# A change to a kernel

A Trainium2 kernel in raw Bass. Each change is traced through the code before it is run; then its result is given, and at the end why.

## The inputs

From the reference program:

~~~python
kernel_name = 'mk_decoder_postln_d2_seqx_r4_c6d460'
~~~

The reference program's inputs, by name, type and shape:

~~~text
x: float32 [4, 512, 512]
ctx_1024: float32 [4, 512, 256]
L0_attn_q_w: float32 [512, 512]
L0_attn_q_b: float32 [512]
L0_attn_k_w: float32 [512, 512]
L0_attn_k_b: float32 [512]
L0_attn_v_w: float32 [512, 512]
L0_attn_v_b: float32 [512]
L0_attn_o_w: float32 [512, 512]
L0_attn_o_b: float32 [512]
L0_xattn_in_proj_w: float32 [512, 256]
L0_xattn_conv_w: float32 [512, 1, 4]
L0_xattn_conv_b: float32 [512]
L0_xattn_x_proj_w: float32 [48, 512]
L0_xattn_dt_proj_w: float32 [512, 16]
L0_xattn_dt_proj_b: float32 [512]
L0_xattn_A_log: float32 [512, 16]
L0_xattn_D: float32 [512]
L0_ffn_w_fc: float32 [1280, 512]
L0_ffn_w_proj: float32 [512, 1280]
L1_attn_weight_qkv: float32 [768, 512]
L1_attn_weight_proj: float32 [512, 512]
L1_xattn_Wq: float32 [512, 2048]
L1_xattn_Wk: float32 [256, 2048]
L1_xattn_Wv: float32 [256, 2048]
L1_xattn_Wo: float32 [2048, 512]
L1_xattn_gq: float32 [128]
L1_xattn_gk: float32 [128]
L1_ffn_lut: float32 [16]
L1_ffn_gate_idx: int32 [1376, 512]
L1_ffn_up_idx: int32 [1376, 512]
L1_ffn_down_idx: int32 [512, 1376]
~~~

## The kernel

This version passes the check below. Parts that the changes do not touch are left out, as marked.

~~~python
from contextlib import ExitStack
import numpy as np
import concourse.bass as bass
from concourse import mybir
F32 = mybir.dt.float32
I32 = mybir.dt.int32
U32 = mybir.dt.uint32
ALU = mybir.AluOpType
ACT = mybir.ActivationFunctionType
AX = mybir.AxisListType
P = 128
B, S, D = 4, 512, 512
KD = D // P
NT = S // P
CTX = 256
KC = CTX // P
H0 = 16
HD = D // H0
DI, NST, DTR, KW = 512, 16, 16, 4
KI = DI // P
# ... lines 21 to 36 left out
START = 1
STORED0 = 16
def after(c, per, k):
    return c * per + k
# ... lines 41 to 52 left out
def build(nc, io, stages=5):
# ... lines 54 to 57 left out
    with ExitStack() as ctx:
# ... lines 59 to 62 left out
        bank = [ctx.enter_context(nc.psum_tensor(f"bank{i}", [P, 512], F32)) for i in range(8)]
        sb = Space(nc, 16512)
        ident = sb("ident", [P, P])
        ones = sb("ones", [P, P])
# ... lines 67 to 69 left out
        xc = sb("xc", [P, 2, NT, D])
        xT = sb("xT", [P, KD, S])
        xo = sb("xo", [P, NT, D])
# ... lines 73 to 82 left out
        ln_sum = sem("ln_sum")
# ... lines 84 to 89 left out
        a_full = sem("a_full")
        a_done = sem("a_done")
        v_full = sem("v_full")
# ... lines 93 to 98 left out
        list4(*[("x", k) for k in range(KD)], *[("k", 0, t) for t in range(NT)], *[("v", 0, t) for t in range(NT)],
              ("q", 0), ("kT", 0))
        for hh in range(XH):
# ... lines 102 to 106 left out
                list4(*[("v", hh // 4 + 1, t) for t in range(NT)])
            if hh + 1 < XH:
                list4(("kT", hh + 1))
            list4(*[("pT", hh, k) for k in range(NT)])
            if hh % 4 == 2 and hh // 4 < 3:
# ... lines 112 to 117 stand in the diff
        L0 = [16 * n for n in (16, 2, 2, 5, 2)]
        def x_count(n, i):
            return 16 * (n * B // 2 + i + 1)
        def hold(eng):
            eng.sem_inc(passed, 1)
        def ln_first(dve, T, k, free, psum, x, scalar=None):
            dve.wait_ge(ln_out, START + free)
            if scalar is None:
                dve.tensor_tensor(rsum[:, k, :], psum, x, ALU.add).then_inc(ln_sum, 1)
            else:
                dve.scalar_tensor_tensor(rsum[:, k, :], psum, scalar, x, ALU.mult, ALU.add)\
                    .then_inc(ln_sum, 1)
            dve.wait_ge(ln_sum, START + T + 1)
            dve.bn_stats(st6[:, k, 0:6], rsum[:, k, :]).then_inc(ln_stats, 1)
            dve.wait_ge(ln_stats, START + T + 1)
            hold(dve)
            dve.bn_aggr(mv[:, k, :], st6[:, k, 0:6]).then_inc(ln_moments, 1)
        def ln_pool(pool, T, k):
            pool.wait_ge(ln_moments, START + T + 1)
            hold(pool)
            pool.tensor_scalar(rstd[:, k, 1:2], mv[:, k, 1:2], LN_EPS, None, ALU.add).then_inc(ln_eps, 1)
            pool.wait_ge(ln_eps, START + T + 1)
            pool.tensor_tensor(rstd[:, k, 0:1], rstd[:, k, 1:2], mhalf[:, 0:1], ALU.pow).then_inc(ln_rstd, 1)
        def ln_last(dve, T, k, dst):
            dve.wait_ge(ln_rstd, START + T + 1)
            dve.tensor_scalar(dst, rsum[:, k, :], mv[:, k, 0:1], rstd[:, k, 0:1],
                              ALU.subtract, ALU.mult).then_inc(ln_out, 1)
        s1 = Space(nc, shared_end)
        wq = s1("wq", [P, KD, D]); wk = s1("wk", [P, KD, D])
        wv = s1("wv", [P, KD, D]); wo = s1("wo", [P, KD, D])
        w_in = s1("w_in", [P, KC, DI])
        w_xp = s1("w_xp", [P, KI, DTR + 2 * NST])
        w_dt = s1("w_dt", [DTR, DI])
        qb = s1("qb", [P, KD]); qbn = s1("qbn", [P, KD])
        rows = s1("rows", [1, 3, D])
        cw = s1("cw", [P, KI, KW]); cb = s1("cb", [P, KI])
        dtb = s1("dtb", [P, KI]); Dc = s1("Dc", [P, KI])
        A = s1("A", [P, KI, NST])
        ctxT = s1("ctxT", [P, KC, S])
        xpad = s1("xpad", [P, KI, S + KW - 1])
# ... lines 158 to 164 stand in the diff
        va = s1("va", [P, NT, 4, P + 2])
        kvb = s1("kvb", [P, 4, P]); ksb = s1("ksb", [P, 4, H0])
        zr = s1("zr", [H0, S])
        er = s1("er", [P, 2, 2, S])
        attnT = xT
        e_t = yacc
        x1 = xo
# ... lines 172 to 174 left out
        xdbl_full = sem("xdbl_full"); xdbl_copied = sem("xdbl_copied"); xdbl_stored = sem("xdbl_stored")
        b_loaded = [sem("b_loaded0"), sem("b_loaded1")]
        sp_e = sem("sp_e"); sp_l = sem("sp_l"); sp_d = sem("sp_d"); sp_s = sem("sp_s")
        sp_a = sem("sp_a"); dt_ready = sem("dt_ready"); du_ready = sem("du_ready")
        neg_ready = sem("neg_ready"); qk_ready = sem("qk_ready"); v_ready = sem("v_ready")
        kv_ready = sem("kv_ready")
        z_full = sem("z_full"); z_eps = sem("z_eps"); z_ready = sem("z_ready")
        rz_ready = sem("rz_ready"); attn_ready = sem("attn_ready")
        dA_ready = sem("dA_ready"); dBu_ready = sem("dBu_ready")
        scanned = sem("scanned"); hC_ready = sem("hC_ready"); y_part = sem("y_part"); y_added = sem("y_added")
        silu_ready = sem("silu_ready"); y_sum = sem("y_sum"); y_gated = sem("y_gated")
        NU = (NST // 2) * KI
        NA1, NV1 = 28, 16
        s2 = Space(nc, shared_end)
        w1 = s2("w1", [P, KD, F0]); w2 = s2("w2", [P, KF0, D])
        am = s2("am", [P, 2, 4])
        hT = s2("hT", [P, KF0, S]); hr = s2("hr", [P, 2, S])
# ... lines 192 to 257 left out
        def _(sp):
# ... lines 259 to 279 left out
            for n, name in enumerate(("k_b", "v_b", "o_b")):
                sp.dma_start(rows[:, n, :], io[name].rearrange("(a d) -> a d", a=1)).then_inc(stage_loaded[0], 16)
            sp.dma_start(cw[:], io["conv_w"].rearrange("(k p) n -> p k n", p=P)).then_inc(stage_loaded[0], 16)
            sp.dma_start(A[:], io["A_log"].rearrange("(k p) n -> p k n", p=P)).then_inc(stage_loaded[0], 16)
            with sp.Fori(0, B // 2) as i:
                for p in range(2):
                    c = 2 * i + p
                    sp.wait_ge(ln_sum, START + after(c, 8, 0))
# ... lines 288 to 291 left out
                    sp.wait_ge(xdbl_copied, START + c + 1)
                    sp.dma_start(bc_dram[bass.ds(c, 1), :, :, :].rearrange("a e n s -> (a e n) s"),
                                 xdbl[DTR:DTR + 2 * NST, :]).then_inc(xdbl_stored, 16)
                    sp.wait_ge(xdbl_stored, START + 16 * (c + 1))
                    hold(sp)
                    for q in range(NST // 2):
                        sp.wait_ge(hC_ready, START + after(c, NU, max(0, (q - 1) * KI)))
# ... lines 299 to 342 left out
        @block.tensor
        def _(pe):
            def group(dst, pairs, inc=None):
                for k, (l, r) in enumerate(pairs):
                    m = pe.matmul(dst, l, r, start=(k == 0), stop=(k == len(pairs) - 1))
# ... lines 348 to 355 stand in the diff
                pe.wait_ge(loaded, START + count)
                for k in range(KD):
                    d = a_bank(n, c, k0 + k)
                    for t in range(NT):
                        m = pe.transpose(d[:, t * P:(t + 1) * P], src[:, t, k * P:(k + 1) * P], ident[:, :])
                    m.then_inc(a_full, 1)
# ... lines 362 to 365 left out
            with pe.Fori(0, B // 2) as i:
                for p in range(2):
                    c = 2 * i + p
                    pe.wait_ge(ctx_loaded, START + 16 * (c + 1))
                    for et in range(KI):
                        d = a_bank(0, c, et)
# ... lines 372 to 418 stand in the diff
                group(bank[6][:, 0:2], [(ones[:, :], am[:, 0, 0:2])], abs_all)
                pe.wait_ge(tern, START + 2)
                with pe.Fori(0, B // 2) as i:
                    for p in range(2):
                        c = 2 * i + p
                        turn(1, c, 0, xc[:, p], x_loaded[p], x_count(1, i))
                        a_ready(1, c, 3)
                        for f in range(KF0):
                            d = a_bank(1, c, 4 + f)
                            group(d[:, :], [(w1[:, k, f * P:(f + 1) * P], xT[:, k, :]) for k in range(KD)], a_full)
                        pe.wait_ge(h_ready, START + after(c, KF0, KF0))
                        pe.wait_ge(ln_sum, START + T0[1] + after(c, 4, 0))
                        for t in range(NT):
                            group(bank[4 + t][:, :], [(hT[:, f, t * P:(t + 1) * P], w2[:, f, :]) for f in range(KF0)], v_full)
            if stages >= 3:
                pe.wait_ge(stage_loaded[2], START + L0[2])
                with pe.Fori(0, B // 2) as i:
                    for p in range(2):
                        c = 2 * i + p
                        turn(2, c, 0, xc[:, p], x_loaded[p], x_count(2, i))
                        a_ready(2, c, 3)
                        for b in range(B):
                            for n in range(2):
                                d = a_bank(2, c, 4 + 2 * b + n)
                                group(d[:, 0:QKV // 2], [(xT[:, k, b * P:(b + 1) * P], wqkv[:, k, n * QKV // 2:(n + 1) * QKV // 2])
                                                         for k in range(KD)], a_full)
                        pe.wait_ge(ln_sum, START + T0[2] + after(c, 4, 0))
                        for b in range(B):
# ... lines 447 to 451 left out
                            m.then_inc(a_full, 1)
                            a_ready(2, c, 12 + b)
                            group(bank[4 + b][:, :], [(at3T[:, k, b * P:(b + 1) * P], wpr[:, k, :]) for k in range(KD)], v_full)
            if stages >= 4:
                pe.wait_ge(stage_loaded[3], START + L0[3])
                with pe.Fori(0, B // 2) as i:
                    for p in range(2):
                        c = 2 * i + p
                        def bank4(*name):
                            k = TILES4[name]
                            pe.wait_ge(a_done, START + A0[3] + after(c, PER_A[3], max(0, k - 2)))
# ... lines 463 to 476 left out
                        def turn_keys(hh):
# ... lines 478 to 481 left out
                            m.then_inc(a_full, 1)
# ... lines 483 to 493 left out
                        def turn_weights(hh):
                            pe.wait_ge(p_ready, START + after(c, 4 * XH, 4 * hh + 4))
                            for k in range(NT):
# ... lines 497 to 499 left out
                                m.then_inc(a_full, 1)
# ... lines 501 to 506 left out
                        for k in range(KD):
# ... lines 508 to 510 left out
                            m.then_inc(a_full, 1)
# ... lines 512 to 534 left out
                        pe.wait_ge(ln_sum, START + T0[3] + after(c, 4, 0))
                        for hh in range(XH):
                            pe.wait_ge(wo_loaded[hh % 2], START + 16 * after(c, XH // 2, hh // 2 + 1))
                            for t in range(NT):
                                m = pe.matmul(bank[4 + t][:, :], oT[:, hh, t * P:(t + 1) * P], woh[:, hh % 2, :],
                                              start=(hh == 0), stop=(hh == XH - 1))
                                if hh == XH - 1:
                                    m.then_inc(v_full, 1)
                                elif t == NT - 1:
                                    m.then_inc(wo_used, 1)
            if stages >= 5:
                pe.wait_ge(stage_loaded[4], START + L0[4])
                with pe.Fori(0, B // 2) as i:
                    for p in range(2):
                        c = 2 * i + p
                        turn(4, c, 0, xc[:, p], x_loaded[p], x_count(4, i))
                        a_ready(4, c, 3)
                        for f, f0, fw in tiles(F1):
                            d = a_bank(4, c, 4 + f)
                            group(d[0:fw, :], [(wg[:, k, f0:f0 + fw], xT[:, k, :]) for k in range(KD)], a_full)
                            pe.wait_ge(h5_ready, START + after(c, KF1, max(0, f - 1)))
                            pe.wait_ge(ln_sum, START + T0[4] + after(c, 4, 0))
                            group(bank[6 + f % 2][0:fw, :], [(wu[:, k, f0:f0 + fw], xT[:, k, :]) for k in range(KD)], v_full)
                        pe.wait_ge(h5_ready, START + after(c, KF1, KF1))
                        pe.wait_ge(down_loaded, START + 32)
                        for t in range(NT):
                            pe.wait_ge(ln_sum, START + T0[4] + after(c, 4, max(0, t - 1)))
                            group(bank[4 + t % 2][:, :], [(h5[0:fw, f, t * P:(t + 1) * P], wdn[0:fw, f, :])
                                                          for f, _, fw in tiles(F1)], v_full)
        @block.scalar
# ... lines 565 to 571 stand in the diff
            act.activation(A[:, :, :], A[:, :, :], ACT.Exp).then_inc(A_exp, 1)
            act.wait_ge(pads_set, START + 3)
            act.wait_ge(A_neg, START + 2)
            with act.Fori(0, B // 2) as i:
                for p in range(2):
# ... lines 577 to 581 left out
                    act.wait_ge(ln_sum, START + after(c, 8, 0))
                    for k in range(KD):
                        d = filled(0, c, 4 + k)
                        bring(xT[:, k, :], d[:, :])
                    def exp_relu(j, k, bias, minus):
                        d = filled(0, c, k)
                        act.wait_ge(qk_ready, START + after(c, 8, max(0, j - 1)))
                        act.activation(er[:, j % 2, 0, :], d[:, :], ACT.Relu, scale=-1.0, bias=minus).then_inc(neg_ready, 1)
                        act.activation(er[:, j % 2, 1, :], d[:, :], ACT.Relu, bias=bias)
                        act.wait_ge(neg_ready, START + after(c, 8, j + 1))
                        act.activation(er[:, j % 2, 0, :], er[:, j % 2, 0, :], ACT.Exp, scale=-1.0).then_inc(a_done, 1)
                    for et in range(KI):
                        act.wait_ge(conv_done, START + after(c, KI, et + 1))
# ... lines 595 to 601 stand in the diff
                        act.activation(e_t[:, et, :], d[:, :], ACT.Abs, bias=dtb[:, et:et + 1]).then_inc(a_done, 1)
                    for et in range(KI):
                        act.wait_ge(a_done, START + A0[0] + after(c, PER_A[0], 8 + et + 1))
                        act.activation(e_t[:, et, :], e_t[:, et, :], ACT.Exp, scale=-1.0).then_inc(sp_e, 1)
                    for et in range(KI):
                        act.wait_ge(sp_e, START + after(c, KI, et + 1))
                        act.activation(du[:, et, :], e_t[:, et, :], ACT.Ln, bias=1.0).then_inc(sp_l, 1)
                    for q in range(NST // 2):
                        for et in range(KI):
                            U = q * KI + et
                            if q == 0:
                                act.wait_ge(dt_ready, START + after(c, KI, et + 1))
                            act.wait_ge(scanned, START + after(c, NU, max(0, U - 1)))
# ... lines 615 to 618 left out
                            if U < 8:
                                if U < KD:
                                    exp_relu(U, 12 + U, qb[:, U:U + 1], qbn[:, U:U + 1])
                                else:
                                    exp_relu(U, 12 + U, 0.0, 0.0)
# ... lines 624 to 630 stand in the diff
                                    bring(er[:, g // 2, g % 2, :], d[:, :])
                    for et in range(KI):
                        act.wait_ge(ln_out, START + after(c, 8, 4))
                        act.activation(xT[:, et, :], x1[:, et, :], ACT.Silu).then_inc(silu_ready, 1)
            if stages >= 2:
                act.wait_ge(ln_sum, START + after(B, 8, -4))
# ... lines 637 to 639 left out
                with act.Fori(0, B // 2) as i:
                    for p in range(2):
                        c = 2 * i + p
                        for k in range(KD):
                            d = filled(1, c, k)
                            bring(xT[:, k, :], d[:, :])
                        for f in range(KF0):
                            d = filled(1, c, 4 + f)
                            act.wait_ge(h_ready, START + after(c, KF0, max(0, f - 1)))
                            act.activation(hr[:, f % 2, :], d[:, :], ACT.Relu, scale=am[:, 1, 0:1]).then_inc(a_done, 1)
            if stages >= 3:
                act.wait_ge(stage_loaded[2], START + L0[2])
                with act.Fori(0, B // 2) as i:
                    for p in range(2):
                        c = 2 * i + p
                        for k in range(KD):
                            d = filled(2, c, k)
                            bring(xT[:, k, :], d[:, :])
# ... lines 658 to 670 left out
                        act.wait_ge(ln_sum, START + T0[2] + after(c, 4, 0))
# ... lines 672 to 683 left out
            if stages >= 4:
                act.wait_ge(stage_loaded[3], START + L0[3])
                act.wait_ge(g2_ready, START + 1)
                with act.Fori(0, B // 2) as i:
                    for p in range(2):
                        c = 2 * i + p
                        def got(*name):
                            k = TILES4[name]
                            act.wait_ge(a_full, START + A0[3] + after(c, PER_A[3], k + 1))
# ... lines 693 to 732 left out
            if stages >= 5:
                act.wait_ge(a_done, START + A0[4])
# ... lines 735 to 743 left out
                with act.Fori(0, B // 2) as i:
                    for p in range(2):
# ... lines 746 to 749 left out
                        for f, f0, fw in tiles(F1):
                            d = filled(4, c, 4 + f)
                            act.wait_ge(h5_ready, START + after(c, KF1, max(0, f - 1)))
                            act.activation(sg[0:fw, f % 2, :], d[0:fw, :], ACT.Silu).then_inc(a_done, 1)
        @block.vector
        def _(dve):
            def norms(n, c, psum_of, x_of, dst_of, k0, v0, scalar=None, between=()):
                def first(t):
                    dve.wait_ge(v_full, START + V0[n] + after(c, PER_V[n], v0 + t + 1))
                    ln_first(dve, T0[n] + after(c, PER_T[n], k0 + t), t % 2, T0[n] + after(c, PER_T[n], max(0, k0 + t - 1)), psum_of(t), x_of(t), scalar)
                def last(t):
                    ln_last(dve, T0[n] + after(c, PER_T[n], k0 + t), t % 2, dst_of(t))
                first(0)
                for step in between:
                    step()
                for t in range(1, NT):
                    first(t)
                    last(t - 1)
                last(NT - 1)
            dve.memset(mhalf[:, :], -0.5)
            dve.memset(ones[:, :], 1.0).then_inc(ones_set, 1)
            dve.memset(xpad[:, :, 0:KW - 1], 0.0).then_inc(pads_set, 1)
            dve.memset(dA[:, :, :, 0:1], 0.0).then_inc(pads_set, 1)
            dve.memset(va[:, :, :, P:P + 2], 1.0).then_inc(pads_set, 1)
            dve.wait_ge(A_exp, START + 1)
            dve.tensor_scalar(A[:, :, :], A[:, :, :], -1.0, None, ALU.mult).then_inc(A_neg, 1)
            dve.tensor_scalar(qbn[:, :], qb[:, :], -1.0, None, ALU.mult).then_inc(A_neg, 1)
            dve.wait_ge(consts_in, START + 48)
            with dve.Fori(0, B // 2) as i:
                for p in range(2):
                    c = 2 * i + p
                    for et in range(KI):
                        cv = h[:, et // 2, et % 2, :]
                        dve.wait_ge(a_done, START + A0[0] + after(c, PER_A[0], et + 1))
                        dve.wait_ge(y_part, START + after(c, NU, 0))
                        dve.tensor_scalar(cv, xpad[:, et, KW - 1:KW - 1 + S], cw[:, et, KW - 1:KW], None, ALU.mult)\
                            .then_inc(conv_step, 1)
                        for j in range(KW - 2, -1, -1):
                            dve.wait_ge(conv_step, START + after(c, 3 * KI, 3 * et + KW - 1 - j))
                            dve.scalar_tensor_tensor(cv, xpad[:, et, j:j + S], cw[:, et, j:j + 1], cv, ALU.mult, ALU.add)\
# ... lines 790 to 800 stand in the diff
                        dve.wait_ge(dBu_ready, START + after(c, NU, U + 1))
                        hf = h[:, s, :, :].rearrange("p n s -> p (n s)")
                        dve.tensor_tensor_scan(hf, dA[:, s, :, :].rearrange("p n s -> p (n s)"), hf, 0.0,
                                               ALU.mult, ALU.add).then_inc(scanned, 1)
                        if et == 0:
# ... lines 806 to 818 stand in the diff
                            j = U - 1
# ... lines 820 to 859 stand in the diff
                    dve.tensor_reduce(am[:, 0, n:n + 1], w[:, :, :].rearrange("p k n -> p (k n)"), AX.X, ALU.add,
                                      apply_absolute_value=True).then_inc(abs_sum, 1)
                dve.wait_ge(abs_all, START + 1)
                dve.tensor_scalar(am[:, 1, 0:2], bank[6][:, 0:2], 1.0 / (D * F0), 1e-5, ALU.mult, ALU.max).then_inc(thr_set, 1)
                dve.wait_ge(thr_set, START + 1)
                dve.tensor_scalar(am[:, 1, 2:4], am[:, 1, 0:2], 0.7, None, ALU.mult).then_inc(thr_set, 1)
                dve.wait_ge(thr_set, START + 2)
                dve.tensor_scalar(am[:, 0, 2:4], am[:, 1, 2:4], -1.0, None, ALU.mult).then_inc(thr_set, 1)
# ... lines 868 to 876 left out
                with dve.Fori(0, B // 2) as i:
                    for p in range(2):
                        c = 2 * i + p
                        for f in range(KF0):
                            dve.wait_ge(a_done, START + A0[1] + after(c, PER_A[1], 4 + f + 1))
                            dve.tensor_tensor(hT[:, f, :], hr[:, f % 2, :], hr[:, f % 2, :], ALU.mult).then_inc(h_ready, 1)
                        dve.wait_ge(stored, STORED0 + 16 * B + 16 * c)
                        norms(1, c, lambda t: bank[4 + t][:, :], lambda t: xc[:, p, t, :], lambda t: xo[:, t, :], 0, 0,
                              scalar=am[:, 1, 1:2])
            if stages >= 3:
                dve.wait_ge(stage_loaded[2], START + L0[2])
                with dve.Fori(0, B // 2) as i:
                    for p in range(2):
                        c = 2 * i + p
                        def scores(b):
                            s = sc[:, b * H0:(b + 1) * H0, 0:b + 1]
                            dve.wait_ge(sm_sub, START + after(c, B, 0))
                            for a in range(b + 1):
                                n = pairs_to(b) + a
                                dve.wait_ge(pr_ready, START + after(c, PAIRS, n + 1))
                                dve.tensor_reduce(s[:, :, a], prod[:, n % 2, :, :, :].rearrange("p g r d -> p (g r) d"),
                                                  AX.X, ALU.add).then_inc(sc_ready, 1)
# ... lines 899 to 907 left out
                        def attend(b):
                            s, r = sce[:, b * H0:(b + 1) * H0, 0:b + 1], ssum[:, b * H0:(b + 1) * H0]
                            dve.wait_ge(sm_exp, START + after(c, B, b + 1))
                            dve.tensor_reduce(r, s, AX.X, ALU.add).then_inc(sm_sum, 1)
                            dve.wait_ge(sm_sum, START + after(c, B, b + 1))
                            dve.reciprocal(r, r).then_inc(sm_one, 1)
                            dve.wait_ge(sm_one, START + after(c, B, b + 1))
                            dve.tensor_tensor(s, s, r.rearrange("p (n a) -> p n a", a=1).to_broadcast([P, H0, b + 1]),
                                              ALU.mult).then_inc(p3_ready, 1)
                            dve.wait_ge(a_done, START + A0[2] + after(c, PER_A[2], 0))
                            dve.wait_ge(p3_ready, START + after(c, B, b + 1))
                            dst = at3[:, b, :].rearrange("p (g r d) -> p g r d", g=KVH, r=QPK)
                            dve.tensor_tensor(dst, weight(b, 0), part(0, (QPK + 1) * HD, 1).to_broadcast([P, KVH, QPK, HD]), ALU.mult)\
                                .then_inc(at_first, 1)
                            dve.wait_ge(at_first, START + after(c, B, b + 1))
                            for a in range(1, b + 1):
                                n = adds_to(b) + a - 1
                                dve.wait_ge(pv_ready, START + after(c, ADDS, n + 1))
                                dve.wait_ge(at_added, START + after(c, ADDS, n))
                                dve.tensor_tensor(dst, dst, pv[:, n % 2, :, :, :], ALU.add).then_inc(at_added, 1)
# ... lines 928 to 937 left out
            if stages >= 4:
# ... lines 939 to 965 left out
                with dve.Fori(0, B // 2) as i:
                    for p in range(2):
                        c = 2 * i + p
                        def key_norms(g):
                            for t in range(NT):
# ... lines 971 to 974 left out
                                dve.tensor_tensor(rsum[:, t % 2, :], kt4[:, t, :], kt4[:, t, :], ALU.mult).then_inc(k_square, 1)
# ... lines 976 to 979 left out
                            dve.tensor_scalar(kss[:, :, :], kss[:, :, :], 1.0 / XD, LN_EPS, ALU.mult, ALU.add).then_inc(k_mean, 1)
                        def key_scale(g):
                            dve.wait_ge(k_pow, START + after(c, 4, g + 1))
                            for t in range(NT):
                                v = kt4[:, t, :].rearrange("p (n d) -> p n d", d=XD)
                                dve.tensor_tensor(v, v, kss[:, t, :].rearrange("p (n a) -> p n a", a=1).to_broadcast([P, 4, XD]),
                                                  ALU.mult).then_inc(k_scaled, 1)
                        def query_mean(hh):
                            dve.wait_ge(rq_full, START + after(c, XH, hh + 1))
                            dve.wait_ge(p_exp, START + after(c, 4 * XH, max(0, 4 * hh - 4)))
                            dve.tensor_scalar(rq[:, hh % 2, 0, :], bank[3][:, 0:4], 1.0 / XD, LN_EPS, ALU.mult, ALU.add).then_inc(rq_raw, 1)
# ... lines 991 to 993 left out
                        for hh in range(XH):
                            for t in range(NT):
                                n = 4 * hh + t
                                dve.wait_ge(v_full, START + V0[3] + after(c, PER_V[3], n + 1))
                                dve.tensor_reduce(sm4[:, t:t + 1], bank[4 + t][:, :], AX.X, ALU.max).then_inc(max_ready, 1)
# ... lines 999 to 1001 left out
                                dve.scalar_tensor_tensor(sm4[:, 4 + t:5 + t], sm4[:, t:t + 1], -1.0, rq[:, hh % 2, 1, t:t + 1],
                                                         ALU.mult, ALU.mult).then_inc(nmax_ready, 1)
                            for t in range(NT):
# ... lines 1005 to 1008 left out
                                dve.tensor_scalar(p4[:, t, :], p4[:, t, :], sm4[:, 12 + t:13 + t], None, ALU.mult).then_inc(p_ready, 1)
# ... lines 1010 to 1017 left out
                        norms(3, c, lambda t: bank[4 + t][:, :], lambda t: xc[:, p, t, :], lambda t: xo[:, t, :], 0, 4 * XH)
            if stages >= 5:
                dve.wait_ge(stage_loaded[4], START + L0[4])
                with dve.Fori(0, B // 2) as i:
                    for p in range(2):
                        c = 2 * i + p
                        for f, f0, fw in tiles(F1):
                            dve.wait_ge(a_done, START + A0[4] + after(c, PER_A[4], 4 + f + 1))
                            dve.wait_ge(v_full, START + V0[4] + after(c, PER_V[4], f + 1))
                            dve.tensor_tensor(h5[0:fw, f, :], bank[6 + f % 2][0:fw, :], sg[0:fw, f % 2, :], ALU.mult).then_inc(h5_ready, 1)
                        dve.wait_ge(stored, STORED0 + 64 * B + 16 * c)
                        norms(4, c, lambda t: bank[4 + t % 2][:, :], lambda t: xc[:, p, t, :], lambda t: xo[:, t, :], 0, KF1)
        @block.gpsimd
        def _(pool):
            def store_chunk(n, c):
                view = places_of if n == 2 else rows_of
                pool.wait_ge(ln_out, START + T0[n] + after(c, PER_T[n], PER_T[n]))
                pool.dma_start(view(kept[n] if n + 1 < stages else out, c), xo[:, :, :]).then_inc(stored, 16)
            for one in sems:
                if one is not stored:
                    pool.sem_inc(one, START)
            pool.dma_start(hexp[:, :], io["c_hexp"]).then_inc(stored, 16)
            pool.wait_ge(ones_set, START + 1)
            with pool.Fori(0, B // 2) as i:
# ... lines 1042 to 1052 stand in the diff
                    def input_of(U):
                        q, et = U // KI, U % KI
                        if et == 0:
                            pool.wait_ge(b_loaded[q % 2], START + after(c, 128, 32 * (q // 2 + 1)))
                        if q == 0:
                            pool.wait_ge(du_ready, START + after(c, KI, et + 1))
# ... lines 1059 to 1076 stand in the diff
            for n in range(1, min(stages, 5)):
                with pool.Fori(0, B // 2) as i:
                    for p in range(2):
                        c = 2 * i + p
                        if n == 2:
                            def scores_of(b):
                                for a in range(b + 1):
                                    m = pairs_to(b) + a
                                    if a == 0:
                                        pool.wait_ge(a_done, START + A0[2] + after(c, PER_A[2], 4 + 2 * b + 2))
                                    pool.wait_ge(sc_ready, START + after(c, PAIRS, max(0, m - 1)))
                                    pool.tensor_tensor(prod[:, m % 2, :, :, :], part(b, 0, QPK),
                                                       part(a, QPK * HD, 1).to_broadcast([P, KVH, QPK, HD]), ALU.mult).then_inc(pr_ready, 1)
                            def values_of(b):
                                for a in range(1, b + 1):
# ... lines 1092 to 1094 left out
                                    pool.tensor_tensor(pv[:, m % 2, :, :, :], weight(b, a),
                                                       part(a, (QPK + 1) * HD, 1).to_broadcast([P, KVH, QPK, HD]), ALU.mult).then_inc(pv_ready, 1)
# ... lines 1097 to 1103 left out
                        if n == 3:
# ... lines 1105 to 1109 left out
                            for hh in range(XH):
# ... lines 1111 to 1115 left out
                                pool.tensor_scalar(r[:, 1, :], r[:, 0, :], float(XD) ** -0.5, None, ALU.mult).then_inc(rq_pow, 1)
# ... lines 1117 to 1154 left out
~~~

## The check

Each version is built for the chip and then run in the instruction-level simulator with its race detector on. The run must end, and the outputs must be finite and agree with the reference within bounds. A version can fail by a data race, a semaphore race, a deadlock, NaN or inf, wrong values, a read of memory that it has not written, or a refusal by the build. The simulator fills memory that was never written with NaN and refuses most reads of bytes that still belong to an earlier tile. The race detector takes semaphore waits and drains, with what follows from them, as order. Queue order serves between TensorE's matmuls and transposes, except in the row-tile case below; on another engine it does not order a compute instruction's write after an earlier compute instruction's read, whatever the distance. It also counts as data races, when nothing orders them, two engines on one PSUM bank and 32-partition quadrant, reads included; two matmuls from different row tiles of one tiling mode into one bank and quadrant; and two Pool instructions in which different Q7 cores both read or both write the same 16 partitions, the cores being counted from each operand's start partition. A wait on an engine's compute instruction covers its earlier compute instructions. Most reads of SBUF or PSUM bytes last written under another tensor's name are refused, padding included.

## Change 1, to the kernel above

~~~diff
--- before.py
+++ after.py
@@ -112,6 +112,7 @@
                 list4(*[("k", hh // 4 + 1, t) for t in range(NT)])
         list4(("o", XH - 1))
         PER_A = [28, 4 + KF0, 16, len(TILES4), 4 + KF1]
+        RING = [2, 4, 4, 3, 4]
         PER_V = [16, 4, 4, 4 * XH + 4, KF1 + 4]
         PER_T = [8, 4, 4, 4, 4]
         A0, V0, T0 = ([sum(per[:n]) * B for n in range(6)] for per in (PER_A, PER_V, PER_T))
@@ -158,7 +159,7 @@
         u = s1("u", [P, KI, S]); dt = s1("dt", [P, KI, S]); du = s1("du", [P, KI, S])
         Bb = s1("Bb", [P, 2, 2, S]); Cb = s1("Cb", [P, 2, 2, S])
         dA = s1("dA", [P, 2, 2, S]); h = s1("h", [P, 2, 2, S])
-        yt = s1("yt", [P, 2, S]); yacc = s1("yacc", [P, KI, S])
+        yt = s1("yt", [P, 4, S]); yacc = s1("yacc", [P, KI, S])
         xdbl = s1("xdbl", [DTR + 2 * NST, S])
         qp = s1("qp", [P, KD, S])
         kp = s1("kp", [P, NT, D])
@@ -348,8 +349,8 @@
                 if inc is not None:
                     m.then_inc(inc, 1)
             def a_bank(n, c, k):
-                pe.wait_ge(a_done, START + A0[n] + after(c, PER_A[n], max(0, k - 3)))
-                return bank[k % 4]
+                pe.wait_ge(a_done, START + A0[n] + after(c, PER_A[n], max(0, k + 1 - RING[n])))
+                return bank[k % RING[n]]
             def a_ready(n, c, k):
                 pe.wait_ge(a_done, START + A0[n] + after(c, PER_A[n], k + 1))
             def turn(n, c, k0, src, loaded, count):
@@ -372,47 +373,76 @@
                         group(d[:, :], [(w_in[:, k, et * P:(et + 1) * P], ctxT[:, k, :]) for k in range(KC)], a_full)
                     turn(0, c, 4, xc[:, p], x_loaded[p], x_count(0, i))
                     pe.wait_ge(u_ready, START + after(c, KI, KI))
-                    group(bank[6][0:DTR + 2 * NST, :], [(w_xp[:, k, :], u[:, k, :]) for k in range(KI)], xdbl_full)
+                    pe.wait_ge(ln_sum, START + after(c, 8, 0))
+                    group(bank[2][0:DTR + 2 * NST, :], [(w_xp[:, k, :], u[:, k, :]) for k in range(KI)], xdbl_full)
                     pe.wait_ge(xdbl_copied, START + c + 1)
                     for et in range(KI):
                         d = a_bank(0, c, 8 + et)
                         group(d[:, :], [(w_dt[:, et * P:(et + 1) * P], xdbl[0:DTR, :])], a_full)
                     a_ready(0, c, 7)
-                    for ft in range(KD):
-                        d = a_bank(0, c, 12 + ft)
-                        group(d[:, :], [(wq[:, k, ft * P:(ft + 1) * P], xT[:, k, :]) for k in range(KD)], a_full)
-                    for n, w in ((0, wk), (1, wv)):
-                        for t in range(NT):
-                            d = a_bank(0, c, 16 + 4 * n + t)
+                    def project(n):
+                        d = a_bank(0, c, 12 + n)
+                        if n < KD:
+                            group(d[:, :], [(wq[:, k, n * P:(n + 1) * P], xT[:, k, :]) for k in range(KD)], a_full)
+                        else:
+                            t, m, w = n % NT, n // NT - 1, (wk, wv)[n // NT - 1]
                             group(d[:, :], [(xT[:, k, t * P:(t + 1) * P], w[:, k, :]) for k in range(KD)]
-                                  + [(ones[0:1, :], rows[0:1, n, :])], a_full)
-                    pe.wait_ge(a_done, START + after(c, PER_A[0], 24))
-                    pe.wait_ge(qk_ready, START + after(c, KD + NT, KD + NT))
-                    for g in range(4):
-                        if g >= 2:
-                            pe.wait_ge(kv_ready, START + after(c, 8, 2 * g - 2))
-                        group(bank[4 + g % 2][:, 0:P + 2], [(kp[:, t, g * P:(g + 1) * P], va[:, t, g, :]) for t in range(NT)], v_full)
-                    pe.wait_ge(kv_ready, START + after(c, 8, 8))
-                    group(bank[7][0:H0, :], [(ksb[:, g, :], qp[:, g, :]) for g in range(4)], z_full)
-                    pe.wait_ge(z_ready, START + c + 1)
-                    for g in range(4):
+                                  + [(ones[0:1, :], rows[0:1, m, :])], a_full)
+                    def keys_values(g):
+                        pe.wait_ge(a_done, START + after(c, PER_A[0], 24))
+                        pe.wait_ge(qk_ready, START + after(c, KD + NT, KD + NT))
+                        pe.wait_ge(kv_ready, START + after(c, 8, max(0, 2 * g - 2)))
+                        group(bank[2 + g % 2][:, 0:P + 2], [(kp[:, t, g * P:(g + 1) * P], va[:, t, g, :]) for t in range(NT)], v_full)
+                    def normalisers():
+                        pe.wait_ge(kv_ready, START + after(c, 8, 8))
+                        group(bank[2][0:H0, :], [(ksb[:, g, :], qp[:, g, :]) for g in range(4)], z_full)
+                    def spread(g):
+                        pe.wait_ge(z_ready, START + c + 1)
                         d = a_bank(0, c, 24 + g)
                         group(d[:, :], [(hexp[:, g * P:(g + 1) * P], zr[:, :])], a_full)
-                    for g in range(4):
-                        if g >= 2:
-                            pe.wait_ge(attn_ready, START + after(c, 4, g - 1))
-                        group(bank[4 + g % 2][:, :], [(kvb[:, g, :], qp[:, g, :])], v_full)
-                    pe.wait_ge(attn_ready, START + after(c, 4, 4))
-                    for t in range(NT):
-                        if t >= 2:
-                            pe.wait_ge(ln_sum, START + after(c, 8, t - 1))
-                        group(bank[4 + t % 2][:, :], [(attnT[:, k, t * P:(t + 1) * P], wo[:, k, :]) for k in range(KD)]
+                    def attend(g):
+                        pe.wait_ge(attn_ready, START + after(c, 4, max(0, g - 1)))
+                        group(bank[2 + g % 2][:, :], [(kvb[:, g, :], qp[:, g, :])], v_full)
+                    def project_out(t):
+                        pe.wait_ge(attn_ready, START + after(c, 4, 4))
+                        pe.wait_ge(ln_sum, START + after(c, 8, max(0, t - 1)))
+                        group(bank[2 + t % 2][:, :], [(attnT[:, k, t * P:(t + 1) * P], wo[:, k, :]) for k in range(KD)]
                               + [(ones[0:1, :], rows[0:1, 2, :])], v_full)
+                    pe.wait_ge(y_sum, START + after(c, KI, 0))
+                    project(0)
+                    project(1)
+                    for U in range(NU):
+                        if U + 2 < KD + 2 * NT:
+                            project(U + 2)
+                        if U == 12:
+                            keys_values(0)
+                            keys_values(1)
+                        if U == 14:
+                            keys_values(2)
+                            keys_values(3)
+                        if U == 16:
+                            normalisers()
+                        if U == 18:
+                            for g in range(4):
+                                spread(g)
+                                if g < 2:
+                                    attend(g)
+                        if U == 21:
+                            attend(2)
+                            attend(3)
+                        if U == 23:
+                            project_out(0)
+                            project_out(1)
+                        if U in (25, 27):
+                            project_out((U - 21) // 2)
+                        pe.wait_ge(y_part, START + after(c, NU, U + 1))
+                        pe.matmul(bank[4 + U % KI][:, :], ident[:, :], yt[:, U % 4, :], start=(U < KI), stop=(U >= NU - KI))\
+                            .then_inc(y_added, 1)
                     pe.wait_ge(y_gated, START + after(c, KI, KI))
                     for t in range(NT):
                         pe.wait_ge(ln_sum, START + after(c, 8, 4 + max(0, t - 1)))
                         for k in range(KI):
-                            m = pe.transpose(bank[4 + t % 2][:, k * P:(k + 1) * P], yacc[:, k, t * P:(t + 1) * P], ident[:, :])
+                            m = pe.transpose(bank[2 + t % 2][:, k * P:(k + 1) * P], yacc[:, k, t * P:(t + 1) * P], ident[:, :])
                         m.then_inc(v_full, 1)
             if stages >= 2:
                 pe.wait_ge(abs_sum, START + 2)
@@ -565,7 +595,7 @@
         def _(act):
             def filled(n, c, k):
                 act.wait_ge(a_full, START + A0[n] + after(c, PER_A[n], k + 1))
-                return bank[k % 4]
+                return bank[k % RING[n]]
             def bring(dst, src, **more):
                 act.activation(dst, src, ACT.Copy, **more).then_inc(a_done, 1)
             act.wait_ge(stage_loaded[0], START + L0[0])
@@ -595,7 +625,7 @@
                         act.activation(u[:, et, :], h[:, et // 2, et % 2, :], ACT.Silu, bias=cb[:, et:et + 1]).then_inc(u_ready, 1)
                     act.wait_ge(xdbl_full, START + c + 1)
                     act.wait_ge(xdbl_stored, START + 16 * c)
-                    act.activation(xdbl[:, :], bank[6][0:DTR + 2 * NST, :], ACT.Copy).then_inc(xdbl_copied, 1)
+                    act.activation(xdbl[:, :], bank[2][0:DTR + 2 * NST, :], ACT.Copy).then_inc(xdbl_copied, 1)
                     for et in range(KI):
                         d = filled(0, c, 8 + et)
                         act.activation(dt[:, et, :], d[:, :], ACT.Relu, bias=dtb[:, et:et + 1])
@@ -624,7 +654,7 @@
                             elif U < 12:
                                 d = filled(0, c, 12 + U)
                                 bring(va[:, U - 8, :, 0:P], d[:, :].rearrange("p (g e) -> p g e", g=4))
-                            if U == 17:
+                            if U == 19:
                                 act.wait_ge(qk_ready, START + after(c, 8, 8))
                                 for g in range(4):
                                     d = filled(0, c, 24 + g)
@@ -790,11 +820,16 @@
                                 .then_inc(conv_step if j else conv_done, 1)
                     for et in range(KI):
                         dve.wait_ge(sp_e, START + after(c, KI, et + 1))
-                        dve.wait_ge(sp_a, START + after(c, KI, max(0, et - 1)))
-                        dve.tensor_scalar(yt[:, et % 2, :], e_t[:, et, :], 1.0, -1.0, ALU.add, ALU.add).then_inc(sp_d, 1)
+                        dve.tensor_scalar(yt[:, et, :], e_t[:, et, :], 1.0, -1.0, ALU.add, ALU.add).then_inc(sp_d, 1)
                         dve.wait_ge(sp_d, START + after(c, KI, et + 1))
-                        dve.scalar_tensor_tensor(yt[:, et % 2, :], yt[:, et % 2, :], -1.0, e_t[:, et, :], ALU.mult, ALU.add)\
+                        dve.scalar_tensor_tensor(yt[:, et, :], yt[:, et, :], -1.0, e_t[:, et, :], ALU.mult, ALU.add)\
                             .then_inc(sp_s, 1)
+                    for et in range(KI):
+                        dve.wait_ge(sp_l, START + after(c, KI, et + 1))
+                        dve.wait_ge(sp_s, START + after(c, KI, et + 1))
+                        dve.tensor_tensor(du[:, et, :], du[:, et, :], yt[:, et, :], ALU.add).then_inc(sp_a, 1)
+                        dve.wait_ge(sp_a, START + after(c, KI, et + 1))
+                        dve.tensor_tensor(dt[:, et, :], dt[:, et, :], du[:, et, :], ALU.add).then_inc(dt_ready, 1)
                     def unit(U):
                         q, et, s = U // KI, U % KI, U % 2
                         dve.wait_ge(dA_ready, START + after(c, NU, U + 1))
@@ -806,13 +841,10 @@
                             dve.wait_ge(b_loaded[q % 2], START + after(c, 128, 32 * (q // 2 + 1)))
                         dve.wait_ge(scanned, START + after(c, NU, U + 1))
                         dve.tensor_tensor(h[:, s, :, :], h[:, s, :, :], Cb[:, q % 2, :, :], ALU.mult).then_inc(hC_ready, 1)
-                        if q:
-                            dve.wait_ge(y_added, START + after(c, NU - KI, max(0, U - KI - 1)))
-                        else:
-                            dve.wait_ge(dt_ready, START + after(c, KI, KI))
+                        dve.wait_ge(y_added, START + after(c, NU, max(0, U - 3)))
+                        dve.wait_ge(dt_ready, START + after(c, KI, KI))
                         dve.wait_ge(hC_ready, START + after(c, NU, U + 1))
-                        dve.tensor_tensor(yt[:, s, :] if q else yacc[:, et, :], h[:, s, 0, :], h[:, s, 1, :], ALU.add)\
-                            .then_inc(y_part, 1)
+                        dve.tensor_tensor(yt[:, U % 4, :], h[:, s, 0, :], h[:, s, 1, :], ALU.add).then_inc(y_part, 1)
                     for U in range(NU):
                         unit(U)
                         if 1 <= U <= KD + NT:
@@ -820,40 +852,41 @@
                             dve.wait_ge(a_done, START + A0[0] + after(c, PER_A[0], 12 + j + 1))
                             dst = qp[:, j, :] if j < KD else kp[:, j - KD, :]
                             dve.tensor_tensor(dst, er[:, j % 2, 0, :], er[:, j % 2, 1, :], ALU.add).then_inc(qk_ready, 1)
-                        if U == 14:
-                            for g in range(4):
-                                b = bank[4 + g % 2]
+                        if U in (13, 15):
+                            for g in (U - 13, U - 12):
+                                b = bank[2 + g % 2]
                                 dve.wait_ge(v_full, START + after(c, PER_V[0], g + 1))
                                 dve.tensor_tensor(kvb[:, g, :], b[:, 0:P], blockmask[:, :], ALU.mult).then_inc(kv_ready, 1)
                                 dve.tensor_scalar(ksb[:, g, :], hmask[:, g, :], b[:, P:P + 1], None, ALU.mult).then_inc(kv_ready, 1)
-                        if U == 16:
+                        if U == 17:
                             dve.wait_ge(z_full, START + c + 1)
-                            dve.tensor_scalar(zr[:, :], bank[7][0:H0, :], 1e-6, None, ALU.add).then_inc(z_eps, 1)
+                            dve.tensor_scalar(zr[:, :], bank[2][0:H0, :], 1e-6, None, ALU.add).then_inc(z_eps, 1)
                             dve.wait_ge(z_eps, START + c + 1)
                             dve.reciprocal(zr[:, :], zr[:, :]).then_inc(z_ready, 1)
-                        if U == 19:
-                            for g in range(4):
+                        if U in (20, 22):
+                            for g in (U - 20, U - 19):
                                 dve.wait_ge(v_full, START + after(c, PER_V[0], 4 + g + 1))
                                 dve.wait_ge(a_done, START + A0[0] + after(c, PER_A[0], 24 + g + 1))
-                                dve.tensor_tensor(attnT[:, g, :], bank[4 + g % 2][:, :], er[:, g // 2, g % 2, :], ALU.mult)\
+                                dve.tensor_tensor(attnT[:, g, :], bank[2 + g % 2][:, :], er[:, g // 2, g % 2, :], ALU.mult)\
                                     .then_inc(attn_ready, 1)
-                        if U in (22, 24, 26, 28):
-                            t = (U - 22) // 2
+                        if U in (26, 28, 30):
+                            t = (U - 26) // 2
                             dve.wait_ge(stored, STORED0 + 16 * c)
                             ln_last(dve, after(c, 8, t), t % 2, x1[:, t, :])
-                        if U in (20, 22, 24, 26):
-                            t = (U - 20) // 2
+                        if U in (24, 26, 28, 30):
+                            t = (U - 24) // 2
                             dve.wait_ge(v_full, START + after(c, PER_V[0], 8 + t + 1))
-                            ln_first(dve, after(c, 8, t), t % 2, after(c, 8, max(0, t - 1)), bank[4 + t % 2][:, :], xc[:, p, t, :])
-                    for et in range(KI):
-                        dve.wait_ge(y_added, START + after(c, NU - KI, NU - 2 * KI + et + 1))
-                        dve.scalar_tensor_tensor(yacc[:, et, :], u[:, et, :], Dc[:, et:et + 1], yacc[:, et, :],
+                            ln_first(dve, after(c, 8, t), t % 2, after(c, 8, max(0, t - 1)), bank[2 + t % 2][:, :], xc[:, p, t, :])
+                    ln_last(dve, after(c, 8, 3), 1, x1[:, 3, :])
+                    for et in range(KI):
+                        dve.wait_ge(y_added, START + after(c, NU, NU - KI + et + 1))
+                        dve.scalar_tensor_tensor(yacc[:, et, :], u[:, et, :], Dc[:, et:et + 1], bank[4 + et][:, :],
                                                  ALU.mult, ALU.add).then_inc(y_sum, 1)
                     for et in range(KI):
                         dve.wait_ge(y_sum, START + after(c, KI, et + 1))
                         dve.wait_ge(silu_ready, START + after(c, KI, et + 1))
                         dve.tensor_tensor(yacc[:, et, :], yacc[:, et, :], xT[:, et, :], ALU.mult).then_inc(y_gated, 1)
-                    norms(0, c, lambda t: bank[4 + t % 2][:, :], lambda t: x1[:, t, :], lambda t: xo[:, t, :], 4, 12)
+                    norms(0, c, lambda t: bank[2 + t % 2][:, :], lambda t: x1[:, t, :], lambda t: xo[:, t, :], 4, 12)
             if stages >= 2:
                 dve.wait_ge(stage_loaded[1], START + L0[1])
                 for n, w in ((0, w1), (1, w2)):
@@ -1042,11 +1075,6 @@
                 for p in range(2):
                     c = 2 * i + p
                     for et in range(KI):
-                        pool.wait_ge(sp_l, START + after(c, KI, et + 1))
-                        pool.wait_ge(sp_s, START + after(c, KI, et + 1))
-                        pool.tensor_tensor(du[:, et, :], du[:, et, :], yt[:, et % 2, :], ALU.add).then_inc(sp_a, 1)
-                        pool.wait_ge(sp_a, START + after(c, KI, et + 1))
-                        pool.tensor_tensor(dt[:, et, :], dt[:, et, :], du[:, et, :], ALU.add).then_inc(dt_ready, 1)
                         pool.wait_ge(dt_ready, START + after(c, KI, et + 1))
                         pool.wait_ge(u_ready, START + after(c, KI, KI))
                         pool.tensor_tensor(du[:, et, :], dt[:, et, :], u[:, et, :], ALU.mult).then_inc(du_ready, 1)
@@ -1059,18 +1087,12 @@
                         pool.wait_ge(y_part, START + after(c, NU, max(0, U - 1)))
                         pool.tensor_tensor(h[:, U % 2, :, :], du[:, et:et + 1, :].to_broadcast([P, 2, S]),
                                            Bb[:, q % 2, :, :], ALU.mult).then_inc(dBu_ready, 1)
-                    def add_part(U):
-                        pool.wait_ge(y_part, START + after(c, NU, U + 1))
-                        pool.wait_ge(y_added, START + after(c, NU - KI, max(0, U - 2 * KI + 1)))
-                        pool.tensor_tensor(yacc[:, U % KI, :], yacc[:, U % KI, :], yt[:, U % 2, :], ALU.add).then_inc(y_added, 1)
-                    for U in range(NU + 2):
-                        if U - 2 >= KI:
-                            add_part(U - 2)
-                        if U in (22, 24, 26, 28):
-                            t = (U - 22) // 2
+                    for U in range(NU):
+                        if U in (26, 28, 30):
+                            t = (U - 26) // 2
                             ln_pool(pool, after(c, 8, t), t % 2)
-                        if U < NU:
-                            input_of(U)
+                        input_of(U)
+                    ln_pool(pool, after(c, 8, 3), 1)
                     for t in range(NT):
                         ln_pool(pool, after(c, 8, 4 + t), t % 2)
                     store_chunk(0, c)
~~~

### Trace

1. Hunks in order.
- `RING = [2, 4, 4, 3, 4]`: stage 0's a-ring shrinks to banks 0 and 1.
- `yt` grows to [P, 4, S], 4 KiB more per partition.
- PE `a_bank` waits `a_done` at k+1-RING and uses `bank[k % RING[n]]`.
- PE stage 0: xdbl, kv, z, attend, out projection and transposes move to banks 2 and 3. They are interleaved with identity matmuls that add `yt[:, U % 4]` into `bank[4 + U % KI]` and increment `y_added`.
- ACT: `filled` uses RING; xdbl is read from bank 2; the spread copy moves to U == 19.
- DVE: softplus uses `yt[:, et]` and loses the `sp_a` wait; the du and dt adds come over from Pool; `unit` writes `yt[:, U % 4]`; steps are rescheduled; `yacc` is written from `bank[4 + et]`.
- Pool: the adds and `add_part` are removed; `ln_pool` moves to U 26, 28, 30 and after the loop.

2. Counts. NU = 8 × 4 = 32. `y_added` now rises 32 per chunk, and both DVE waits use `after(c, NU, ...)`. `v_full` gets 4 + 4 + 4 + 4 = 16, matching PER_V[0]. `a_full` gets 4 + 4 + 4 + 12 + 4 = 28. For RING 4, k+1-4 = k-3, so stages 1, 2 and 4 are unchanged. Stage 3 uses `bank4`; its bank choice is left out. The SBUF total cannot be formed from the printed lines.

3. Ring of two. Tile k needs `a_done` ≥ k-1, meaning tile k-2 of the same bank is released. Tile 8: ACT issues Relu, then Abs with the increment, which covers the Relu. In `exp_relu` the Exp increments after both Relu reads, on the same engine. Banks 0 and 1 are touched only by PE and ACT in stage 0, so no third reader exists.

4. Does the interleaving deadlock?
- At U, PE `project(U + 2)` is tile 14+U and needs tile 12+U released. ACT does that at its U, after `scanned` ≥ U-1 and `qk_ready` ≥ U-1. DVE gives both by its U-1 step. DVE `unit(U)` needs `y_added` ≥ U-3, which PE gave at U-4.
- U = 12: `keys_values` needs `a_done` 24 (ACT U = 11) and `qk_ready` 8 (DVE U = 8). DVE at 13 waits `v_full` 1 and 2; PE reaches 12 after `y_part` 12.
- U = 14 needs `kv_ready` 2 and 4 from DVE at 13, and `unit(13)` needs only `y_added` 10.
- U = 18: `spread(2)` is tile 26 and needs `a_done` 25 from ACT at U = 19. ACT there waits `scanned` 18, from `unit(17)`. `spread(0)` needs `z_ready` from DVE at 17. DVE is blocked by PE only at 20 (`v_full` 5, 6; `a_done` 25, 26), all reachable.
- U = 21 needs `attn_ready` 1, 2 (DVE 20); `unit(20)` needs `y_added` 17. U = 23 needs 4 (DVE 22). U = 25 gives t = 2 with `ln_sum` 1 (DVE 24); U = 27 gives t = 3 with `ln_sum` 2 (DVE 26).
- Pool at 26 runs `ln_pool(0)` before `input_of(26)`; it needs `ln_first(0)` at DVE 24, and DVE 26 needs it. After the loop, `ln_last(3)` meets Pool's trailing `ln_pool(3)`.
Each of these waits is met by work that does not depend on it, so no cycle appears.

5. Banks 2 and 3, writer against reader.
- xdbl write waits `ln_sum` 8c, the previous chunk's last norm read. PE waits `xdbl_copied` before going on.
- kv g = 2 waits `kv_ready` 2, g = 3 waits 4; `normalisers` waits 8.
- `attend(0)` follows `spread(0)`'s `z_ready` wait, which covers the `z_eps` read of bank 2.
- `attend(2)` waits `attn_ready` 1, `attend(3)` waits 2; `project_out` waits 4 and `ln_sum` t-1.
- Transposes wait `ln_sum` 4 + max(0, t-1).
- The bias matmul from `ones[0:1]` starts at partition 0, as the other matmuls into its bank do.
Stage 1 entry: tile 2 into bank 2 waits only `a_done`, but PE first waits `abs_sum` 2, incremented by DVE after all stage 0 norms. That orders it.

6. Banks 4 to 7. `start=(U < KI)` opens each bank once with a full [128, 512] write, one group per bank. DVE reads `bank[4 + et]` after `y_added` 28+et+1, the last matmul to that bank; PE is then writing other banks. The next chunk waits `y_sum` 4c. `scalar_tensor_tensor` takes one PSUM input, which is legal. The fp32 identity product keeps the values within rounding.

7. `yt` slots. `unit(U)` writes slot U % 4 after `y_added` ≥ U-3, that is matmul U-4 done. For U < 4 it waits `dt_ready` 4, covering the softplus reads. The softplus writes of the next chunk follow DVE's wait on `y_added` 32 in the `yacc` loop, so PE's reads are finished.

8. Moved adds. `du + yt` waits `sp_l` and `sp_s`. The `dt` add waits `sp_a`; ACT's Relu write of `dt` precedes the Ln behind `sp_l`. Pool's `du = dt * u` waits `dt_ready`, covering DVE's read of `du`.

9. `e_t = yacc`. The new `yacc` write comes after DVE saw `sp_l` 4 and `dt_ready` 4, so ACT's Ln reads and DVE's own reads are covered. In the next chunk ACT writes `e_t` after `ln_sum` 8c; that follows `v_full` from the transposes that read `yacc`.

10. `er` at U == 19: ACT waits `qk_ready` 8 before overwriting. DVE reads slot g after `a_done` 24+g+1. In the next chunk `exp_relu` follows `ln_sum` 8c, later than `attn_ready`.

11. `x1 = xo` and `attnT = xT`. `ln_last` at 26 waits `stored`; the trailing one follows it on DVE. ACT's Silu waits `ln_out` 4, now reached by the trailing `ln_last(3)`, and writes `xT`. Did PE finish reading `attnT`? `ln_first(3)` waited `v_full` 12 from `project_out(3)`, which precedes `ln_out` 4. DVE's `attnT` writes wait `v_full` 5, later than every `project` read. At U = 26, `ln_last(0)` precedes `ln_first(1)` with free 0 on slot 1; at 28, `ln_first(2)` waits `ln_out` 1 for slot 0. Slots alternate correctly.

12. Semaphore ordering. `y_added` has one producer. Can PE run a later increment past a pending DVE wait? PE's matmul U needs `y_part` U+1, which follows DVE's wait in `unit(U)`. After the loop DVE waits 29 to 32 while PE issues matmuls 28 to 31 from a single in-order engine; the Trainium skill's page "PSUM — Partial Sum Buffer" states matmuls complete in program order, so each count names one matmul. `dt_ready` and `sp_a` each keep a single producer, now DVE.

13. Weighing. No race, cycle or unwritten read was found in the printed lines. The riskiest new access is DVE's write of `yt[:, U % 4, :]` against PE's read, closed by `dve.wait_ge(y_added, START + after(c, NU, max(0, U - 3)))`. The remaining risks are the extra 4 KiB and lines left out. The forecast is a pass.

Verdict before the run: it passes the check (chance of passing: 72 in 100).

### Result

The version passed the check.

## Why change 1 passed

A near version read memory that it had not written, or went out of bounds:

~~~text
RuntimeError: Attempt to read data for psum tensor bank6 (id: 7) accessed memory that's uninitialized
~~~

From that version to this one:

~~~diff
--- before.py
+++ after.py
@@ -626,5 +626,5 @@
                     act.wait_ge(xdbl_full, START + c + 1)
                     act.wait_ge(xdbl_stored, START + 16 * c)
-                    act.activation(xdbl[:, :], bank[6][0:DTR + 2 * NST, :], ACT.Copy).then_inc(xdbl_copied, 1)
+                    act.activation(xdbl[:, :], bank[2][0:DTR + 2 * NST, :], ACT.Copy).then_inc(xdbl_copied, 1)
                     for et in range(KI):
                         d = filled(0, c, 8 + et)
~~~

The rule comes from the code: every PSUM result that the change moves to another bank has to move at its writer and at its reader together. The xdbl projection is the case that the near version tests: its writer is on TensorE and its reader on ScalarE. The passing version writes `bank[2][0:DTR + 2 * NST, :]` with the `xdbl_full` increment and copies `bank[2][0:DTR + 2 * NST, :]` after `act.wait_ge(xdbl_full, START + c + 1)`.

The near version moved the matmul but left the copy on `bank[6]`. In chunk 0 the first write of `bank[6]` is the identity matmul `bank[4 + U % KI]` at U = 2. TensorE reaches it only after `pe.wait_ge(xdbl_copied, START + c + 1)`, so the copy always comes first. That matches the message, an uninitialized read of `bank6`. In the original kernel the same copy was safe because TensorE wrote xdbl into `bank[6]`. On a chip (not run) the copy would take stale PSUM contents.

The other tight place is `yt[:, U % 4, :]`, held by `dve.wait_ge(y_added, START + after(c, NU, max(0, U - 3)))`, which covers matmul U - 4.

The trace in hindsight. Steps 1 and 5 decided it: xdbl is written to and read from bank 2, with the copy ordered after the matmul by `xdbl_full` and the next write of the bank ordered after the copy by `xdbl_copied`. Steps 6 and 7 closed banks 4 to 7 and the `yt` slots. Step 11 holds: "At U = 26, `ln_last(0)` precedes `ln_first(1)` with free 0 on slot 1; at 28, `ln_first(2)` waits `ln_out` 1". `ln_first` waits `ln_out` ≥ START + free with free = max(0, t - 1): t = 1 gives 0, t = 2 gives 1, so the words hold on recount. Step 2 left the SBUF total and stage 3's bank choice to left-out lines; the pass settles both for the build and simulator only.

To carry over. When a change renumbers PSUM banks, list each moved result and match the bank in its matmul with the bank in every reader on the other engines. For a reader left on the old bank, find the first write to that bank in program order.
